# A change to a kernel

A Trainium2 kernel in raw Bass. Each change is traced through the code before it is run; then its result is given, and at the end why.

## The inputs

From the reference program:

~~~python
kernel_name = 'mk_adj_preln_d4_adj_128_f2ca2a'
~~~

The reference program's inputs, by name, type and shape:

~~~text
x: float32 [64, 256, 128]
adj: float32 [64, 256, 256]
L0_gnn_W: float32 [128, 128]
L0_gnn_b: float32 [128]
L1_gnn_att_w: float32 [256]
L1_gnn_att_b: float32 []
L2_gnn_W1: float32 [256, 128]
L2_gnn_b1: float32 [128]
L2_gnn_g1: float32 [128]
L2_gnn_be1: float32 [128]
L2_gnn_W2: float32 [256, 128]
L2_gnn_b2: float32 [128]
L2_gnn_g2: float32 [128]
L2_gnn_be2: float32 [128]
L3_gnn_ws0: float32 [128, 128]
L3_gnn_bs0: float32 [128]
L3_gnn_wd0: float32 [128, 128]
L3_gnn_bd0: float32 [128]
L3_gnn_wn0: float32 [128, 128]
L3_gnn_bn0: float32 [128]
L3_gnn_wu0: float32 [384, 128]
L3_gnn_bu0: float32 [128]
L3_gnn_ws1: float32 [128, 128]
L3_gnn_bs1: float32 [128]
L3_gnn_wd1: float32 [128, 128]
L3_gnn_bd1: float32 [128]
L3_gnn_wn1: float32 [128, 128]
L3_gnn_bn1: float32 [128]
L3_gnn_wu1: float32 [384, 128]
L3_gnn_bu1: float32 [128]
L3_gnn_ws2: float32 [256, 128]
L3_gnn_bs2: float32 [128]
L3_gnn_wd2: float32 [256, 128]
L3_gnn_bd2: float32 [128]
L3_gnn_wn2: float32 [256, 128]
L3_gnn_bn2: float32 [128]
L3_gnn_wu2: float32 [384, 128]
L3_gnn_bu2: float32 [128]
L3_gnn_ws3: float32 [384, 128]
L3_gnn_bs3: float32 [128]
L3_gnn_wd3: float32 [384, 128]
L3_gnn_bd3: float32 [128]
L3_gnn_wn3: float32 [384, 128]
L3_gnn_bn3: float32 [128]
L3_gnn_wu3: float32 [384, 128]
L3_gnn_bu3: float32 [128]
~~~

## The kernel

This version passes the check below. Parts that the changes do not touch are left out, as marked.

~~~python
from contextlib import ExitStack
import concourse.bass as bass
from concourse import mybir
P = 128
ALU = mybir.AluOpType
ACT = mybir.ActivationFunctionType
AX = mybir.AxisListType
F32 = mybir.dt.float32
BF16 = mybir.dt.bfloat16
I32 = mybir.dt.int32
U32 = mybir.dt.uint32
B, N, D = 64, 256, 128
NB = N // P
GB = 4
GROUPS = B // GB
# ... lines 16 to 21 left out
    def sb(self, name, shape, dtype=F32):
        return self.stack.enter_context(self.nc.sbuf_tensor(self.prefix + name, shape, dtype))
    def psum(self, name, shape, dtype=F32):
        return self.stack.enter_context(self.nc.psum_tensor(self.prefix + name, shape, dtype))
    def sem(self, name):
        return self.stack.enter_context(self.nc.semaphore(self.prefix + name))
def prepare(nc, w, keep):
    with ExitStack() as stack:
# ... lines 30 to 40 left out
        loaded, consts, turned, copied, folded, kept, widened, biased, stored = (
            s.sem(n) for n in ("loaded", "consts", "turned", "copied", "folded", "kept", "widened", "biased", "stored"))
# ... lines 43 to 51 left out
        def _(sp):
            n = 0
            def load(dst, src):
                sp.dma_start(dst, src).then_inc(loaded, 16)
# ... lines 56 to 75 left out
            sp.wait_ge(loaded, 16 * n)
            sp.sem_inc(stored, 1)
        ident, neg_half = keep["ident"], keep["neg_half"]
        @block.gpsimd
        def _(pool):
            nc.gpsimd.memset(ident[:], 0.0).then_inc(consts, 1)
# ... lines 82 to 90 left out
        def _(pe):
            pe.wait_ge(stored, 1)
            pe.wait_ge(consts, 4)
            def turn(i):
                if i >= 2:
                    pe.wait_ge(copied, i - 1)
                nc.tensor.transpose(ps_turn[i % 2][:, 0:P], raw[:, i, :], ident[:]).then_inc(turned, 1)
# ... lines 98 to 116 left out
        def _(act):
            for i in range(len(tiles)):
                act.wait_ge(turned, i + 1)
                if i >= 2:
                    act.wait_ge(folded, i - 1)
                nc.scalar.activation(rawT[:, i % 2, :], ps_turn[i % 2][:, 0:P], ACT.Copy).then_inc(copied, 1)
        @block.vector
        def _(dve):
            dve.wait_ge(stored, 1)
# ... lines 126 to 155 left out
RANKS = 21
SLOTS = N + 8
# ... lines 158 to 164 stand in the diff
def of(b):
    return slice(b * NB, (b + 1) * NB)
class Plan:
    def __init__(self, nc, start):
        self.nc, self.at, self.number = nc, start, 0
    def take(self, size):
        first = self.at
        self.at += -(-size // 32) * 32
        return first
    def view(self, name, shape, first, dtype=F32):
        return self.nc.alloc_sbuf_tensor_at("v_" + name, shape, dtype, offset=first)
    def sb(self, name, shape, dtype=F32):
        size = 2 if dtype == BF16 else 4
        for n in shape[1:]:
            size *= n
        return self.view(name, shape, self.take(size), dtype)
def network(nc, w, keep, out):
    with ExitStack() as stack:
        s = Scope(nc, stack, "n_")
        ident, neg_half, bc = keep["ident"], keep["neg_half"], keep["broadcast"]
        plan = Plan(nc, keep["free_from"])
# ... lines 186 to 188 left out
        adj_x = plan.sb("adj_x", [P, UNITS, N])
        adj_l3 = plan.sb("adj_l3", [P, GB, NB, N])
# ... lines 191 to 197 stand in the diff
        own = plan.sb("own", [P, UNITS, D])
        hT2 = plan.sb("hT2", [P, GB, N])
        h3 = plan.sb("h3", [P, GB, NB, D])
        W1c, b1c = keep["W1"], bc["L2_gnn_b1"]
# ... lines 202 to 208 stand in the diff
        normed = plan.sb("normed", [P, UNITS, D])
        hn = plan.sb("hn", [P, UNITS, D])
# ... lines 211 to 226 left out
        onehot = plan.view("onehot", [P, 2, NB, UNITS * P], at, BF16)
# ... lines 228 to 231 left out
        diag = [plan.view(f"diag{i}", [P, UNITS, D], at + i * UNITS * D * 4) for i in range(2)]
# ... lines 233 to 260 left out
        n_slots = plan.sb("n_slots", [1, GROUPS], I32)
# ... lines 262 to 279 left out
        names = ("consts", "w1_ready",
# ... lines 281 to 286 left out
                 "u_clipped", "artanh_ready", "sigmoid_ready", "gated", "c_ready", "s_made", "s_read", "norm2_ready",
                 "norm1_ready", "targ_ready", "th_ready", "x1_ready",
# ... lines 289 to 302 stand in the diff
        x_stored = [s.sem(f"x_stored{b}") for b in range(GB)]
        bank_a = s.psum("bank_a", [P, 2, 512])
# ... lines 305 to 311 stand in the diff
        ps_m = [t[:].rearrange("p c (u d) -> p (c u) d", d=D) for t in (bank_b, bank_c)]
        ps_s = [bank_b[:, 0], bank_b[:, 1], bank_a[:, 0], bank_a[:, 1]]
        ps_l3 = [bank_c[:, i].rearrange("p (k n) -> p k n", k=NB) for i in range(2)]
# ... lines 315 to 320 stand in the diff
        def node_terms(b):
            return ps_m[1 - b // 2][:, (b % 2) * 4:(b % 2) * 4 + 4].rearrange("p (k t) d -> p k t d", t=2)
        def wide(t):
            return t[:].rearrange("p (a d) -> p a d", a=1).broadcast_to((P, UNITS, D))
        @block.sync
        def _(sp):
            def load(dst, z, done):
                for b in range(GB):
                    sp.dma_start(dst(b), w["adj"][bass.ds(z * GB + b, 1)].rearrange(
# ... lines 330 to 332 left out
            def load_x(z):
                sp.wait_ge(sem["var0_ready"], z)
                sp.sem_inc(keep["held"], 1)
                sp.dma_start(ring[:, bass.ds((z % RING) * GB, GB)], w["x"][bass.ds(z * GB, GB)].rearrange(
                    "b (k p) d -> p b k d", p=P)).then_inc(x_in, 16)
            def load_extract(a):
# ... lines 339 to 349 stand in the diff
                    sp.wait_ge(sem["signed"], (g + 3) * (2 * UNITS))
                    sp.sem_inc(keep["held"], 1)
                    sp.wait_ge(sem["adj_turned"], (g + 3) * GB)
                    sp.sem_inc(keep["held"], 1)
                    load_l0(g + 3)
                if l3:
                    for b in range(GB):
                        sp.wait_ge(sem["x_ready"], (g - 1) * GB + (b + 1))
                        sp.sem_inc(keep["held"], 1)
                        sp.dma_start(out[bass.ds((g - 1) * GB + b, 1)].rearrange("b (k p) d -> p (b k) d", p=P),
                                     xout[:, b, :, 0]).then_inc(x_stored[b], 16)
                    if refill:
                        sp.wait_ge(sem["f_made"], g * (4 * GB))
                        sp.sem_inc(keep["held"], 1)
                        load_l3(g)
                if l0:
                    load_x(g + 3)
            load_l0(0)
            sp.dma_start(ring[:, 0:GB], w["x"][0:GB].rearrange("b (k p) d -> p b k d", p=P)).then_inc(x_in, 16)
            load_extract(0)
            load_l3(0)
            sp.wait_ge(sem["degree_ready"], 1)
            sp.wait_ge(sem["signed"], 2 * UNITS)
            sp.wait_ge(sem["adj_turned"], GB)
# ... lines 374 to 386 stand in the diff
        def _(pool):
            nc.gpsimd.memset(half[:], 0.5)
            nc.gpsimd.memset(cols[:], 0.0)
            nc.gpsimd.memset(ident16[:], 0.0)
            nc.gpsimd.memset(zero16[:], 0.0)
            nc.gpsimd.iota(node_of[:], [[P, NB]], base=0, channel_multiplier=1, allow_small_or_imprecise_dtypes=True)
# ... lines 393 to 395 left out
            nc.gpsimd.affine_select(out=ident16[:], in_=ident16[:], compare_op=ALU.not_equal, fill=1.0, base=0,
                                    pattern=[[-1, P]], channel_multiplier=1)
# ... lines 398 to 404 stand in the diff
            def layer0_powers(z_):
                pool.wait_ge(sem["var0_ready"], z_ + 1)
# ... lines 407 to 422 left out
            def slots(g):
                pool.wait_ge(sem["slots_ready"], g + 1)
                n = pool.value_load(n_slots[0:1, bass.ds(g, 1)], min_val=7, max_val=N)
                pairs = pool.snap((n + 1) // 2)
                before = pool.snap(count)
                def shift(par, steps, half_):
                    units = slice(half_ * HALF, (half_ + 1) * HALF)
# ... lines 430 to 460 stand in the diff
                    done = pool.snap(a * GB)
                    pool.wait_ge(sem["pc_ready"], a + 1)
# ... lines 463 to 478 left out
                if l1:
                    if u:
                        pool.wait_ge(sem["agg_done"], g + 1)
                        pool.sem_inc(keep["held"], 1)
# ... lines 483 to 494 left out
                if u:
                    pool.wait_ge(sem["mv3_ready"], g + 1)
                    pool.sem_inc(keep["held"], 1)
# ... lines 498 to 509 left out
            mix(-1, l3=False, u=False)
            slots(0)
            mix(0, l3=False)
            with pool.Fori(1, GROUPS - 2) as g:
                slots(g)
                mix(g)
            slots(GROUPS - 2)
            mix(GROUPS - 2, l0=False)
            slots(GROUPS - 1)
            mix(GROUPS - 1, l1=False, l0=False)
            mix(GROUPS, l1=False, l0=False, u=False)
        @block.scalar
        def _(act):
            count = act.alloc_register("before_act")
            n_pairs = act.alloc_register("pairs_act")
            kept = act.alloc_register("chunks_act")
            act.sem_inc(sem["msg_ready"], 6)
            act.sem_inc(sem["diag_ready"], 1)
            act.sem_inc(sem["index_kept"], 1)
            act.reg_mov(count, 0)
            act.reg_mov(kept, 0)
            def count_signs(z_, u):
                if u >= 1:
                    act.wait_ge(sem["signed"], (z_ * UNITS + (u - 1)) * 2 + 2)
                where = bass.ds(z_ * UNITS + u, 1)
# ... lines 535 to 539 left out
            def layer0_degrees(z_):
# ... lines 541 to 549 left out
                act.sem_inc(sem["degree_ready"], 1)
            def layer0_keep_adjT(z_, b):
                act.wait_ge(sem["adj_turned"], z_ * GB + (b + 1))
                nc.scalar.activation(adjT[:, b].rearrange("p k n -> p (k n)"), bank_a[:, b % 2], ACT.Copy)\
                    .then_inc(sem["adjT_kept"], 1)
            def layer0_keep_sums(z_):
                for i in range(2):
                    act.wait_ge(sem["sum_made"], z_ * GB + (2 * i + 2))
                    nc.scalar.activation(sumT[:, 2 * i:2 * i + 2], bank_a[:, i].rearrange("p (b n) -> p b n", b=2),
                                         ACT.Copy).then_inc(sem["sum_kept"], 1)
# ... lines 560 to 563 left out
            def squares(t, b):
# ... lines 565 to 574 left out
                nc.scalar.activation(adjT3[:, b], ps_l3[b % 2], ACT.Copy).then_inc(sem["adjT3_kept"], 1)
            def keep_sd(t, l, b):
# ... lines 577 to 579 left out
                nc.scalar.activation(sd[:, b], ps_l3[b % 2], ACT.Copy).then_inc(sem["sd_kept"], 1)
            def keep_f(t, l, b):
                act.wait_ge(sem["f_made"], t * (4 * GB) + (l * GB + b + 1))
                nc.scalar.activation(fT[:, b, L3_SLOT[l + 1]], ps_f[b % 2], ACT.Tanh,
                                     bias=keep["l3_c"][:, l:l + 1]).then_inc(sem["f_kept"], 1)
# ... lines 585 to 593 stand in the diff
                act.reg_mov(n_pairs, (n + 1) // 2)
            def keep_index():
                chunks = act.snap((act.snap(n_pairs) * 2 + P + 2) // P)
# ... lines 597 to 612 stand in the diff
                    act.wait_ge(sem["m_made"], done + (b + 1))
                    nc.scalar.activation(parts[:, of(b), 0], node_terms(b)[:, :, 0], ACT.Copy).then_inc(sem["hi_ready"], 1)
                def keep_mid(b):
                    act.wait_ge(sem["rest_ready"], done + (b + 1))
                    nc.scalar.activation(parts[:, of(b), 1], m[:, of(b)], ACT.Copy).then_inc(sem["mid_ready"], 1)
# ... lines 618 to 630 left out
            def slots(g):
                pairs = act.snap(n_pairs)
                before = act.snap(count)
                def gelu(par, steps, half_):
                    units = slice(half_ * HALF, (half_ + 1) * HALF)
                    act.wait_ge(sem["z_ready"], steps * 2 + (half_ + 1))
                    act.wait_ge(sem["summed"], steps * 2 + (half_ + 1))
# ... lines 638 to 651 stand in the diff
                        for half_ in range(2):
                            act.wait_ge(sem["z_made"], step * 2 + (half_ + 1))
# ... lines 654 to 660 stand in the diff
                        slot = act.snap(i * 2 + par)
                        act_step(par, act.snap(before + slot), slot)
                act.reg_add(count, count, pairs * 2)
                after = act.snap(count)
                gelu(0, act.snap(after - 1), 1)
# ... lines 666 to 672 stand in the diff
                    act.wait_ge(sem["cols_turned"], a * 2 + (i + 1))
                    for q in range(4):
                        ins = nc.scalar.activation(rows[0:RANKS, 2 * i:2 * i + 2, q],
                                                   bank_a[32 * q:32 * q + RANKS, i].rearrange("p (b n) -> p b n", b=2), ACT.Copy)
                    ins.then_inc(sem["rows_kept"], 1)
                def sigmoid(b):
                    act.wait_ge(sem["gate_made"], a * GB + (b + 1))
                    nc.scalar.activation(gate[:, b], bank_a[:, b % 2], ACT.Sigmoid).then_inc(sem["sigmoid_ready"], 1)
# ... lines 681 to 683 left out
                if l3:
                    for i in range(2):
                        act.wait_ge(sem["h3_turned"], t * 2 + (i + 1))
                        nc.scalar.activation(fT[:, 2 * i:2 * i + 2, 0], bank_c[:, i].rearrange("p (b n) -> p b n", b=2),
                                             ACT.Copy).then_inc(sem["h3_kept"], 1)
                if l1:
                    for i in range(2):
                        act.wait_ge(sem["h_turned"], a * GB + (2 * i + 2))
                        nc.scalar.activation(hT[:, 2 * i:2 * i + 2], bank_a[:, i].rearrange("p (b n) -> p b n", b=2),
                                             ACT.Copy).then_inc(sem["hT_kept"], 1)
                if u:
                    act.wait_ge(sem["agg_done"], g + 1)
                    nc.scalar.activation(aggT[:], ps_agg, ACT.Copy).then_inc(sem["agg_kept"], 1)
# ... lines 697 to 778 left out
                if l0:
                    signs_of(range(4, UNITS))
# ... lines 781 to 787 stand in the diff
                act.preload_act_table_set(GELU_TABLES)
                if l1:
                    start_slots(a, act.snap(count))
# ... lines 791 to 798 left out
            mix(-1, l3=False, u=False)
            slots(0)
            mix(0, l3=False)
            with act.Fori(1, GROUPS - 2) as g:
                slots(g)
                mix(g)
            slots(GROUPS - 2)
            mix(GROUPS - 2, l0=False)
            slots(GROUPS - 1)
            mix(GROUPS - 1, l1=False, l0=False)
            mix(GROUPS, l1=False, l0=False, u=False)
        @block.vector
        def _(dve):
# ... lines 812 to 815 left out
            v.memset(value[:], 0.0)
# ... lines 817 to 824 left out
            count = dve.alloc_register("before_dve")
            dve.sem_inc(sem["z_made"], 2)
            dve.reg_mov(count, 0)
            def nodes(z_):
                first = dve.snap((z_ % RING) * GB)
                return ring[:, bass.ds(first, GB)].rearrange("p b k d -> p (b k) d")
            def split(first):
                two = slice(first, first + 2)
# ... lines 833 to 845 left out
            def layer0_stats(z_):
                dve.wait_ge(x_in, z_ * 16 + 16)
                dve.sem_inc(keep["held"], 1)
# ... lines 849 to 878 left out
            def layer0_moved(z_):
# ... lines 880 to 885 left out
                dve.sem_inc(keep["held"], 1)
# ... lines 887 to 894 left out
            def needed_slots(a):
                dve.wait_ge(sem["signed"], a * (2 * UNITS) + 2 * UNITS)
                group = bass.ds(a * UNITS, UNITS)
# ... lines 898 to 902 left out
            def keep_slots(a):
# ... lines 904 to 906 left out
                v.tensor_scalar(n_slots[0:1, bass.ds(a, 1)], needed_g[:], 7.0, float(N), ALU.max, ALU.min)
                dve.drain().then_inc(sem["slots_ready"], 1)
            def take_slots(a, part_, between=None):
# ... lines 910 to 914 left out
                dve.sem_inc(keep["held"], 1)
                n = dve.value_load(n_slots[0:1, bass.ds(a, 1)], min_val=7, max_val=N)
                full = dve.snap(((n + 1) // 2 * 2 + 10) // 8 - 1)
                def eight(r, more):
# ... lines 919 to 923 left out
                    v.tensor_copy(value[:, these, bass.ds(r * 8, 8)], top[:, these])
# ... lines 925 to 928 left out
                    v.tensor_copy(index[:, these, bass.ds(r * 8, 8)], top_at[:, these])
# ... lines 930 to 933 left out
                with dve.Fori(1, full) as r:
# ... lines 935 to 946 left out
            def split_nodes(a):
                for b in range(GB):
                    dve.wait_ge(sem["hi_ready"], a * GB + (b + 1))
                    v.tensor_tensor(m[:, of(b)], node_terms(b)[:, :, 0], parts[:, of(b), 0],
                                    ALU.subtract).then_inc(sem["rest_ready"], 1)
# ... lines 952 to 960 stand in the diff
                pairs = dve.snap((n + 1) // 2)
                before = dve.snap(count)
                def normalise(par, half_):
                    for u in range(half_ * HALF, (half_ + 1) * HALF):
                        ins = v.scalar_tensor_tensor(z[par][:, u], ps_m[par][:, u], prstd[:, u:u + 1],
                                                     bc["L2_gnn_g1"][:], ALU.mult, ALU.mult)
                    ins.then_inc(sem["z_made"], 1)
                def dve_step(par, step, first=False):
                    for half_ in range(2):
                        dve.wait_ge(sem["gathered"], (step + g) * 2 + (half_ + 1))
                        for two in range(half_ * (HALF // 2), (half_ + 1) * (HALF // 2)):
                            ins = v.bn_stats(pstats[:, par, two].rearrange("p u c -> p (u c)"),
                                             ps_m[par][:, 2 * two:2 * two + 2].rearrange("p u d -> p d u"))
                        ins.then_inc(sem["stats_done"], 1)
                        if not first:
                            dve.wait_ge(sem["prstd_ready"], step + 1)
                            dve.wait_ge(sem["msg_ready"], step * 2 + (half_ + 1))
                            normalise(1 - par, half_)
                    dve.wait_ge(sem["stats_done"], step * 2 + 2)
                    v.tensor_scalar(pvar[:].rearrange("p (q u) -> p q u", u=2), pstats[:, par, :, :, 2], 1.0 / D, LN_EPS,
                                    ALU.mult, ALU.add).then_inc(sem["pvar_ready"], 1)
                    pick(dve.snap(step + g * 2 + 2), par)
                dve_step(0, before, first=True)
                dve_step(1, dve.snap(before + 1))
                with dve.Fori(1, pairs) as i:
                    for par in range(2):
                        dve_step(par, dve.snap(before + (i * 2 + par)))
                dve.reg_add(count, count, pairs * 2)
                after = dve.snap(count)
                dve.wait_ge(sem["gathered"], (after + g) * 2 + 2)
                for half_ in range(2):
                    dve.wait_ge(sem["prstd_ready"], after + 1)
                    dve.wait_ge(sem["msg_ready"], after * 2 + (half_ + 1))
                    normalise(1, half_)
            def mix(g, l1=True, l0=True, l3=True, u=True):
# ... lines 996 to 1056 left out
                def update_x():
# ... lines 1058 to 1061 left out
                    dve.sem_inc(keep["held"], 1)
# ... lines 1063 to 1112 left out
                def tangents():
# ... lines 1114 to 1138 left out
                    ins.then_inc(sem["s_read"], 1)
# ... lines 1140 to 1179 left out
                def store_output(b):
                    dve.wait_ge(sem["f_turned"], t * GB + (b + 1))
                    first = dve.snap((t % RING) * GB + b)
# ... lines 1183 to 1245 left out
                if l1:
                    move()
                    after = dve.snap(count)
                    first_ahead = dve.snap(after + a * 2)
# ... lines 1250 to 1253 left out
                if l1:
                    normalise_nodes(a)
                    pick(first_ahead, 0)
# ... lines 1257 to 1264 left out
                if l1:
                    pick(first_ahead + 1, 1)
            for piece in (layer0_stats, layer0_eps, layer0_normed, layer0_scaled, layer0_z, layer0_moved, layer0_variance):
                piece(0)
            mix(-1, l3=False, u=False)
            slots(0)
            mix(0, l3=False)
            with dve.Fori(1, GROUPS - 2) as g:
                slots(g)
                mix(g)
            slots(GROUPS - 2)
            mix(GROUPS - 2, l0=False)
            slots(GROUPS - 1)
            mix(GROUPS - 1, l1=False, l0=False)
            mix(GROUPS, l1=False, l0=False, u=False)
        @block.tensor
        def _(pe):
            pe.wait_ge(sem["consts"], 1)
            pe.wait_ge(sem["w1_ready"], 1)
            count = pe.alloc_register("before_pe")
            n_pairs = pe.alloc_register("pairs_pe")
            turned = pe.alloc_register("chunks_pe")
            pe.sem_inc(sem["summed"], 6)
            pe.reg_mov(count, 0)
            pe.reg_mov(turned, 0)
            def layer0_turn(z_, b):
# ... lines 1291 to 1293 left out
                for ki in range(NB):
                    for kj in range(NB):
                        ins = nc.tensor.transpose(bank_a[:, b % 2, kj * N + ki * P:kj * N + (ki + 1) * P],
                                                  adj_l0[:, b * NB + ki, kj * P:(kj + 1) * P], ident[:])
# ... lines 1298 to 1304 left out
            def layer0_out(z_, b):
                pe.wait_ge(sem["sum_kept"], z_ * 2 + (b // 2 + 1))
                for k in range(NB):
# ... lines 1308 to 1319 stand in the diff
                pairs = pe.snap(n_pairs)
                before = pe.snap(count)
                def gather(par, number, half_):
                    pe.wait_ge(sem["seeded"], number * 2 + (half_ + 1))
                    for u in range(half_ * HALF, (half_ + 1) * HALF):
                        b = u // NB
                        for k in range(NB):
                            for t in range(3):
                                ins = nc.tensor.matmul(ps_m[par][:, u], onehot[:, par, k, u * P:(u + 1) * P],
                                                       parts[:, b * NB + k, t], start=False, stop=False,
                                                       skip_group_check=True)
                    ins.then_inc(sem["gathered"], 1)
# ... lines 1332 to 1339 stand in the diff
                    ins.then_inc(sem["summed"], 1)
                first_ahead = pe.snap(before + g * 2)
                pe.wait_ge(sem["parts_ready"], g * GB + GB)
# ... lines 1343 to 1356 stand in the diff
                            aggregate(par, pe.snap(step - 1), half_)
                pe_step(0, before, 0, first=True)
                pe_step(1, pe.snap(before + 1), 1, second=True)
                with pe.Fori(1, pairs) as i:
                    for par in range(2):
                        slot = pe.snap(i * 2 + par)
                        pe_step(par, pe.snap(before + slot), slot)
                pe.reg_add(count, count, pairs * 2)
                after = pe.snap(count)
                for par in range(2):
                    for half_ in range(2):
                        aggregate(par, pe.snap(after + par - 1), half_)
                for b in range(2):
                    ins = nc.tensor.matmul(bank_d[:, b], zero16[:, 0:P], zero16[:], start=False, stop=True, skip_group_check=True)
                ins.then_inc(sem["agg_done"], 1)
            def mix(g, l1=True, l0=True, l3=True, u=True):
                a, z_, t = g + 1, g + 2, g - 1
                after = pe.snap(count)
                def turn_features():
                    for b in range(GB):
                        for k in range(NB):
                            ins = nc.tensor.transpose(bank_c[:, b // 2, (b % 2) * N + k * P:(b % 2) * N + (k + 1) * P],
                                                      h3[:, b, k], ident[:])
                        if b % 2:
                            ins.then_inc(sem["h3_turned"], 1)
                def turn_adjacency(b):
# ... lines 1383 to 1387 left out
                    for kr in range(NB):
                        for kc in range(NB):
                            ins = nc.tensor.transpose(ps_l3[b % 2][:, kc, kr * P:(kr + 1) * P], adj_l3[:, b, kr, kc * P:(kc + 1) * P],
                                                      ident[:])
                    ins.then_inc(sem["adj3_turned"], 1)
                def spread_norms(b):
# ... lines 1394 to 1396 left out
                    for q in range(2):
                        for k in range(NB):
                            ins = nc.tensor.transpose(ps_norms[b % 2][:, q, k * P:(k + 1) * P],
                                                      inv[:, b, q, k:k + 1].broadcast_to((P, P)), ident[:])
# ... lines 1401 to 1434 left out
                def turn_output(b):
# ... lines 1436 to 1438 left out
                    for k in range(NB):
                        ins = nc.tensor.transpose(ps_out[b % 2][:, k * P:(k + 1) * P],
                                                  fT[:, b, L3_SLOT[4], k * P:(k + 1) * P], ident[:])
                    ins.then_inc(sem["f_turned"], 1)
                def update():
                    pe.wait_ge(sem["agg_kept"], g + 1)
                    for i in range(UNITS):
                        b, k = divmod(i, NB)
                        nc.tensor.matmul(flat_agg[:, i * P:(i + 1) * P], hT2[:, b, k * P:(k + 1) * P], keep["W2"][:, 0],
                                         start=True, stop=False)
                        ins = nc.tensor.matmul(flat_agg[:, i * P:(i + 1) * P], aggT[:, b, k * P:(k + 1) * P], keep["W2"][:, 1],
# ... lines 1450 to 1458 stand in the diff
                            ins = nc.tensor.transpose(quarter(b)[:, k * P:(k + 1) * P], h[:, b * NB + k, 0:D], ident[:])
                        ins.then_inc(sem["h_turned"], 1)
                def attention():
                    if u:
                        pe.wait_ge(sem["z_made"], after * 2 + 2)
# ... lines 1464 to 1471 left out
                    nc.tensor.transpose(bank_b[0:1, 1, 0:P], needed_p[:], ident[:]).then_inc(sem["needed_turned"], 1)
                def turn_cols():
                    pe.wait_ge(sem["cols_ready"], a + 1)
                    for b in range(GB):
                        for k in range(NB):
                            ins = nc.tensor.transpose(quarter(b)[:, k * P:(k + 1) * P],
                                                      cols[:, b * NB + k].rearrange("p q c -> p (q c)"), ident[:])
                        if b % 2:
                            ins.then_inc(sem["cols_turned"], 1)
                def gate_logits(b):
# ... lines 1482 to 1484 left out
                    for kj in range(NB):
                        ins = nc.tensor.matmul(bank_a[:, b % 2, kj * N:(kj + 1) * N], rows[0:RANKS, b, 2, kj * P:(kj + 1) * P],
# ... lines 1487 to 1499 left out
                def support(b):
                    if b < 2:
                        pe.wait_ge(sem["index_kept"], pe.snap(turned) + 1)
# ... lines 1503 to 1513 left out
                def load_slots():
                    pe.wait_ge(sem["slots_ready"], a + 1)
                    n = pe.value_load(n_slots[0:1, bass.ds(a, 1)], min_val=7, max_val=N)
                    pe.reg_mov(n_pairs, (n + 1) // 2)
                def turn_index():
                    pe.wait_ge(sem["pair_read"], a * GB + GB)
                    pe.wait_ge(sem["index_ready"], a + 1)
                    chunks = pe.snap((pe.snap(n_pairs) * 2 + P + 2) // P)
                    first = pe.snap(turned)
                    with pe.Fori(0, chunks) as c:
                        pe.wait_ge(sem["index_kept"], first + c + 1)
                        for i in range(UNITS):
                            ins = nc.tensor.matmul(ps_index[:, i * P:(i + 1) * P], index[:, i, bass.ds(c * P, P)], ident16[:],
# ... lines 1527 to 1544 stand in the diff
                    pe.wait_ge(sem["h2_kept"], a + 1)
                    if l3:
                        pe.wait_ge(sem["sd_kept"], (t + 1) * (4 * GB))
# ... lines 1548 to 1561 left out
                if u or l3:
                    pe.wait_ge(sem["z_made"], after * 2 + 2)
# ... lines 1564 to 1639 left out
                    for b in range(GB):
                        support(b)
# ... lines 1642 to 1649 stand in the diff
                if l1:
                    start_slots()
# ... lines 1652 to 1665 left out
            mix(-1, l3=False, u=False)
            slots(0)
            mix(0, l3=False)
            with pe.Fori(1, GROUPS - 2) as g:
                slots(g)
                mix(g)
            slots(GROUPS - 2)
            mix(GROUPS - 2, l0=False)
            slots(GROUPS - 1)
            mix(GROUPS - 1, l1=False, l0=False)
            mix(GROUPS, l1=False, l0=False, u=False)
def build(nc, w, out):
    with ExitStack() as stack:
# ... lines 1679 to 1681 left out
        keep = {
            "ident": s.sb("ident", [P, P]), "neg_half": s.sb("neg_half", [P, 16]),
            "ones16": s.sb("ones16", [P, P], BF16),
            "broadcast": bc,
            "held": s.sem("held"),
# ... lines 1687 to 1697 left out
def kernel(**inputs):
# ... lines 1699 to 1703 left out
    for name in INPUTS:
# ... lines 1705 to 1708 left out
        w[name] = nc.dram_tensor("in_" + name, a.shape, mybir.dt.from_np(a.dtype), kind="ExternalInput").ap()
# ... lines 1710 to 1712 left out
~~~

## The check

Each version is built for the chip and then run in the instruction-level simulator with its race detector on. The run must end, and the outputs must be finite and agree with the reference within bounds. A version can fail by a data race, a semaphore race, a deadlock, NaN or inf, wrong values, a read of memory that it has not written, or a refusal by the build. The simulator fills memory that was never written with NaN and refuses most reads of bytes that still belong to an earlier tile.

## Change 1, to the kernel above

~~~diff
--- before.py
+++ after.py
@@ -158,7 +158,6 @@
 CHUNKS = -(-SLOTS // P)
 UNITS = GB * NB
 HALF = UNITS // 2
-BY_ACT = 6
 LOWEST = -3.4028235e38
 RING = 4
 L3_SLOT = (0, 1, 2, 2, 2)
@@ -191,7 +190,7 @@
         cols = plan.sb("cols", [P, UNITS, 4, 32])
         sign_sums = plan.sb("sign_sums", [P, 2, B * NB])
         value = plan.sb("value", [P, UNITS, SLOTS])
-        indexT = plan.sb("indexT", [P, CHUNKS, UNITS * P], BF16)
+        indexT = plan.sb("indexT", [P, UNITS * P], BF16)
         at = plan.take(UNITS * 3 * P * 2)
         parts = plan.view("parts", [P, UNITS, 3, D], at, BF16)
         index = plan.view("index", [P, UNITS, CHUNKS * P], at, BF16)
@@ -202,7 +201,7 @@
         ident16 = plan.sb("ident16", [P, P], BF16)
         zero16 = plan.sb("zero16", [P, 4 * P], BF16)
         node_of = plan.sb("node_of", [P, NB])
-        spread = plan.sb("spread", [P, UNITS * P], BF16)
+        spread = plan.sb("spread", [P, 2, UNITS * P], BF16)
         junk = plan.sb("junk", [P, 2, N], BF16)
         signs = junk
         junk3 = plan.sb("junk3", [P, 2, N], BF16)
@@ -289,14 +288,16 @@
                  "index_cleared", "needed_ready", "needed_turned", "slots_ready", "index_ready", "index_turned", "index_kept",
                  "nvar_ready", "nrstd_ready", "normed_ready", "h2_turned", "h2_kept", "m_made", "own_ready", "hi_ready",
                  "rest_ready", "mid_ready", "parts_ready", "bits_set", "seeded",
-                 "spread_made", "spread_kept", "onehot_ready", "gathered", "stats_done", "pvar_ready", "prstd_ready",
-                 "diag_ready", "diag2_ready", "summed", "z_made", "z_ready", "msg_ready", "agg_done", "agg_kept",
+                 "onehot_ready", "gathered", "stats_done", "pvar_ready", "prstd_ready",
+                 "diag_ready", "summed", "z_made", "z_ready", "msg_ready", "agg_done", "agg_kept",
                  "upd_made", "upd_read", "upd_var_ready", "upd_rstd_ready", "upd_scaled", "upd_shifted", "x2_ready",
                  "mv3_ready", "var3_ready", "rstd3_ready", "h3_ready", "h3_turned", "h3_kept", "adj3_turned",
                  "adjT3_kept", "row_squared", "col_squared", "summed3", "clamped3", "inv_ready", "norms_spread",
                  "scaled3", "sd_made", "sd_kept", "f_made", "f_kept", "f_turned", "x_ready")
         sem = {n: s.sem(n) for n in names}
         x_in = s.sem("x_in")
+        index_stored = s.sem("index_stored")
+        spread_in = [s.sem(f"spread_in{i}") for i in range(2)]
         adj_in = [s.sem(f"adj_in{b}") for b in range(GB)]
         adjx_in = [s.sem(f"adjx_in{b}") for b in range(GB)]
         adj3_in = [s.sem(f"adj3_in{b}") for b in range(GB)]
@@ -305,7 +306,6 @@
         bank_b = s.psum("bank_b", [P, 2, 512])
         bank_c = s.psum("bank_c", [P, 2, 512])
         bank_d = s.psum("bank_d", [P, 2, 512])
-        ps_spread = bank_a[:].rearrange("p c n -> p (c n)")
         flat_agg = bank_d[:].rearrange("p c n -> p (c n)")
         ps_agg = flat_agg.rearrange("p (b n) -> p b n", b=GB)
         ps_index = bank_b[:].rearrange("p c n -> p (c n)")
@@ -315,6 +315,7 @@
         ps_norms = [bank_d[:, i].rearrange("p (k n) -> p k n", k=NB) for i in range(2)]
         ps_f = [bank_d[:, i, 0:N] for i in range(2)]
         ps_out = [bank_d[:, i, N:2 * N] for i in range(2)]
+        slot_rows = nc.dram_tensor("slot_rows", (CHUNKS * P, UNITS * P), BF16, kind="Internal").ap()
         block = stack.enter_context(nc.Block())
         def quarter(b):
             return bank_a[:, b // 2, (b % 2) * N:(b % 2) * N + N]
@@ -339,11 +340,49 @@
                 load(lambda b: adj_x[:, of(b)], a, adjx_in)
             def load_l3(t):
                 load(lambda b: adj_l3[:, b], t, adj3_in)
-            def mix(g, extract=True, l0=True, l3=True, refill=True):
+            n_pairs = sp.alloc_register("pairs_sp")
+            count = sp.alloc_register("before_sp")
+            stored = sp.alloc_register("chunks_sp")
+            sp.reg_mov(count, 0)
+            sp.reg_mov(stored, 0)
+            sp.sem_inc(index_stored, 16)
+            def spread_out(slot, par):
+                sp.dma_start(spread[:, par], slot_rows[bass.ds(slot, 1)].broadcast_to((P, UNITS * P)))\
+                    .then_inc(spread_in[par], 16)
+            def first_spreads(a):
+                sp.wait_ge(sem["slots_ready"], a + 1)
+                sp.sem_inc(keep["held"], 1)
+                n = sp.value_load(n_slots[0:1, bass.ds(a, 1)], min_val=7, max_val=N)
+                sp.reg_mov(n_pairs, (n + 1) // 2)
+                chunks = sp.snap((sp.snap(n_pairs) * 2 + P + 2) // P)
+                first = sp.snap(stored)
+                with sp.Fori(0, chunks) as c:
+                    sp.wait_ge(sem["index_kept"], first + c + 1)
+                    sp.sem_inc(keep["held"], 1)
+                    sp.dma_start(slot_rows[bass.ds(c * P, P)], indexT[:]).then_inc(index_stored, 16)
+                sp.reg_add(stored, stored, chunks)
+                sp.wait_ge(index_stored, sp.snap(stored) * 16 + 16)
+                sp.sem_inc(keep["held"], 1)
+                sp.wait_ge(sem["onehot_ready"], sp.snap(count) + (a * 2 + 1))
+                sp.sem_inc(keep["held"], 1)
+                for par in range(2):
+                    spread_out(par, par)
+            def slots(a):
+                pairs = sp.snap(n_pairs)
+                before = sp.snap(sp.snap(count) + a * 2)
+                with sp.Fori(1, pairs + 1) as i:
+                    for par in range(2):
+                        sp.wait_ge(sem["onehot_ready"], before + (i * 2 + par))
+                        sp.sem_inc(keep["held"], 1)
+                        spread_out(i * 2 + par, par)
+                sp.reg_add(count, count, pairs * 2)
+            def mix(g, extract=True, l0=True, l3=True, refill=True, l1=True):
                 if extract:
                     sp.wait_ge(sem["index_ready"], g + 2)
                     sp.sem_inc(keep["held"], 1)
                     load_extract(g + 2)
+                if l1:
+                    first_spreads(g + 1)
                 if l0:
                     sp.wait_ge(sem["degree_ready"], g + 3)
                     sp.sem_inc(keep["held"], 1)
@@ -374,13 +413,18 @@
             load_l0(1)
             load_x(1)
             mix(-1, l3=False)
+            slots(0)
             mix(0, l3=False)
+            slots(1)
             with sp.Fori(1, GROUPS - 3) as g:
                 mix(g)
+                slots(g + 1)
             mix(GROUPS - 3, l0=False)
+            slots(GROUPS - 2)
             mix(GROUPS - 2, extract=False, l0=False)
-            mix(GROUPS - 1, extract=False, l0=False)
-            mix(GROUPS, extract=False, l0=False, refill=False)
+            slots(GROUPS - 1)
+            mix(GROUPS - 1, extract=False, l0=False, l1=False)
+            mix(GROUPS, extract=False, l0=False, refill=False, l1=False)
             for b in range(GB):
                 sp.wait_ge(x_stored[b], 16 * GROUPS)
         @block.gpsimd
@@ -398,7 +442,6 @@
             pool.drain().then_inc(sem["consts"], 1)
             minus_half = neg_half[:, 0:UNITS]
             count = pool.alloc_register("before_pool")
-            pool.sem_inc(sem["diag2_ready"], 1)
             pool.sem_inc(sem["prstd_ready"], 1)
             pool.sem_inc(sem["z_ready"], 2)
             pool.reg_mov(count, 0)
@@ -430,31 +473,22 @@
                     pool.wait_ge(sem["z_made"], steps * 2 + (half_ + 1))
                     nc.gpsimd.tensor_tensor(z[par][:, units], z[par][:, units], wide(bc["L2_gnn_be1"])[:, units],
                                             ALU.add).then_inc(sem["z_ready"], 1)
-                def diagonals(par, steps, slot):
-                    pool.wait_ge(sem["summed"], steps * 2 + 2)
-                    for u in range(BY_ACT, UNITS):
-                        ins = nc.gpsimd.tensor_tensor(diag[par][:, u], ident[:],
-                                                      value[:, u, bass.ds(slot, 1)].broadcast_to((P, P)), ALU.mult)
-                    ins.then_inc(sem["diag2_ready"], 1)
-                def pool_step(par, step, slot, first=False):
+                def pool_step(par, step, first=False):
                     if not first:
                         shift(1 - par, step, 0)
                     pool.wait_ge(sem["pvar_ready"], step + 1)
                     nc.gpsimd.tensor_tensor(prstd[:], pvar[:], minus_half, ALU.pow).then_inc(sem["prstd_ready"], 1)
                     if not first:
                         shift(1 - par, step, 1)
-                        diagonals(1 - par, step, slot - 1)
-                pool_step(0, before, 0, first=True)
-                pool_step(1, pool.snap(before + 1), 1)
+                pool_step(0, before, first=True)
+                pool_step(1, pool.snap(before + 1))
                 with pool.Fori(1, pairs) as i:
                     for par in range(2):
-                        slot = pool.snap(i * 2 + par)
-                        pool_step(par, pool.snap(before + slot), slot)
+                        pool_step(par, pool.snap(before + (i * 2 + par)))
                 pool.reg_add(count, count, pairs * 2)
                 after = pool.snap(count)
                 shift(1, after, 0)
                 shift(1, after, 1)
-                diagonals(1, after, pool.snap(pairs * 2 - 1))
             def mix(g, l1=True, l0=True, l3=True, u=True):
                 a, z_, t = g + 1, g + 2, g - 1
                 if l1:
@@ -585,9 +619,6 @@
             def seed(par, half_):
                 units = slice(half_ * HALF, (half_ + 1) * HALF)
                 nc.scalar.activation(ps_m[par][:, units], own[:, units], ACT.Copy).then_inc(sem["seeded"], 1)
-            def keep_spread(g, ahead):
-                act.wait_ge(sem["spread_made"], ahead + (g + 1))
-                nc.scalar.activation(spread[:], ps_spread, ACT.Copy).then_inc(sem["spread_kept"], 1)
             def load_slots(a):
                 act.wait_ge(sem["slots_ready"], a + 1)
                 n = act.value_load(n_slots[0:1, bass.ds(a, 1)], min_val=7, max_val=N)
@@ -597,16 +628,13 @@
                 first = act.snap(kept)
                 with act.Fori(0, chunks) as c:
                     act.wait_ge(sem["index_turned"], first + c + 1)
-                    nc.scalar.activation(indexT[:, bass.ds(c, 1)].rearrange("p a n -> p (a n)"), ps_index,
-                                         ACT.Copy).then_inc(sem["index_kept"], 1)
+                    act.wait_ge(index_stored, (first + c) * 16 + 16)
+                    nc.scalar.activation(indexT[:], ps_index, ACT.Copy).then_inc(sem["index_kept"], 1)
                 act.reg_add(kept, kept, chunks)
             def start_slots(g, before):
-                first_ahead = act.snap(before + g * 2)
                 act.wait_ge(sem["h2_turned"], g + 1)
                 nc.scalar.activation(hT2[:], ps_m[0].rearrange("p (b k) d -> p b (k d)", b=GB), ACT.Relu)\
                     .then_inc(sem["h2_kept"], 1)
-                act.wait_ge(sem["onehot_ready"], first_ahead + 1)
-                keep_spread(g, first_ahead + 1)
             def split_m(a):
                 done = act.snap(a * GB)
                 def keep_hi(b):
@@ -638,14 +666,11 @@
                     nc.scalar.activation(msg[par][:, units], z[par][:, units], ACT.Gelu).then_inc(sem["msg_ready"], 1)
                 def diagonals(par, steps, slot):
                     act.wait_ge(sem["summed"], steps * 2 + 2)
-                    for u in range(BY_ACT):
+                    for u in range(UNITS):
                         ins = nc.scalar.activation(diag[par][:, u], ident[:], ACT.Copy,
                                                    scale=value[:, u, bass.ds(slot, 1)])
                     ins.then_inc(sem["diag_ready"], 1)
                 def act_step(par, step, slot, first=False, second=False):
-                    ahead = act.snap(step + g * 2 + 2)
-                    act.wait_ge(sem["onehot_ready"], ahead)
-                    keep_spread(g, ahead)
                     if not (first or second):
                         gelu(par, act.snap(step - 1), 1)
                     if not first:
@@ -654,7 +679,6 @@
                             seed(1 - par, half_)
                         gelu(1 - par, step, 0)
                         diagonals(1 - par, step, slot - 1)
-                act_step(0, before, 0, first=True)
                 act_step(1, act.snap(before + 1), 1, second=True)
                 with act.Fori(1, pairs) as i:
                     for par in range(2):
@@ -666,7 +690,6 @@
                 gelu(1, after, 0)
                 diagonals(1, after, act.snap(pairs * 2 - 1))
                 gelu(1, after, 1)
-                act.wait_ge(sem["onehot_ready"], after + (g * 2 + 2))
             def mix(g, l1=True, l0=True, l3=True, u=True):
                 a, z_, t = g + 1, g + 2, g - 1
                 def keep_rows(i):
@@ -781,7 +804,6 @@
                 if l1:
                     act.wait_ge(sem["targ_ready"], a + 1)
                     nc.scalar.activation(small["th"][:], small["targ"][:], ACT.Tanh).then_inc(sem["th_ready"], 1)
-                    keep_spread(a, act.snap(act.snap(count) + a * 2))
                 if l3:
                     for b in range(GB):
                         keep_f(t, 3, b)
@@ -952,9 +974,9 @@
                     v.tensor_tensor(own[:, of(b)], node_terms(b)[:, :, 1], b1c[:].rearrange(
                         "p (a d) -> p a d", a=1).broadcast_to((P, NB, D)), ALU.add).then_inc(sem["own_ready"], 1)
             def pick(ahead, par):
-                dve.wait_ge(sem["spread_kept"], ahead + 1)
+                dve.wait_ge(spread_in[par], (ahead + (2 - par)) * 8)
                 for k in range(NB):
-                    ins = v.tensor_scalar(onehot[:, par, k], spread[:], node_of[:, k:k + 1], None, ALU.is_equal)
+                    ins = v.tensor_scalar(onehot[:, par, k], spread[:, par], node_of[:, k:k + 1], None, ALU.is_equal)
                 ins.then_inc(sem["onehot_ready"], 1)
             def slots(g):
                 n = dve.value_load(n_slots[0:1, bass.ds(g, 1)], min_val=7, max_val=N)
@@ -1308,12 +1330,6 @@
                     ins = nc.tensor.matmul(quarter(b)[:, k * P:(k + 1) * P], sumT[:, b, k * P:(k + 1) * P], keep["W0"][:],
                                            start=True, stop=True)
                 ins.then_inc(sem["out_made"], 1)
-            def spread_out(slot):
-                for c in range(2):
-                    ins = nc.tensor.matmul(bank_a[:, c], ident16[:, bass.ds(slot % P, 1)].broadcast_to((P, P)),
-                                           indexT[:, bass.ds(slot // P, 1), c * 512:(c + 1) * 512].rearrange("p a n -> p (a n)"),
-                                           start=True, stop=True)
-                ins.then_inc(sem["spread_made"], 1)
             def slots(g):
                 for b in range(2):
                     nc.tensor.matmul(bank_d[:, b], zero16[:, 0:P], zero16[:], start=True, stop=False, skip_group_check=True)
@@ -1332,8 +1348,6 @@
                 def aggregate(par, steps, half_):
                     pe.wait_ge(sem["msg_ready"], steps * 2 + (half_ + 5))
                     pe.wait_ge(sem["diag_ready"], steps + 1)
-                    if half_ == 1:
-                        pe.wait_ge(sem["diag2_ready"], steps + 1)
                     for u in range(half_ * HALF, (half_ + 1) * HALF):
                         ins = nc.tensor.matmul(ps_agg[:, u // NB, (u % NB) * P:(u % NB + 1) * P], msg[par][:, u], diag[par][:, u],
                                                start=False, stop=False, skip_group_check=True)
@@ -1343,14 +1357,10 @@
                 pe.wait_ge(sem["onehot_ready"], first_ahead + 1)
                 for half_ in range(2):
                     gather(0, pe.snap(before + g), half_)
-                pe.wait_ge(sem["spread_kept"], first_ahead + 2)
-                spread_out(2)
                 def pe_step(par, step, slot, first=False, second=False):
                     ahead = pe.snap(step + g * 2 + 2)
                     pe.wait_ge(sem["onehot_ready"], ahead)
                     gather(1 - par, pe.snap(step + g + 1), 0)
-                    pe.wait_ge(sem["spread_kept"], ahead + 1)
-                    spread_out(slot + 3)
                     gather(1 - par, pe.snap(step + g + 1), 1)
                     if not (first or second):
                         for half_ in range(2):
@@ -1450,9 +1460,6 @@
                                                start=False, stop=True)
                     ins.then_inc(sem["upd_made"], 1)
                 def turn_h():
-                    if u:
-                        pe.wait_ge(sem["spread_kept"], after + (g + 1) * 2)
-                        pe.wait_ge(sem["spread_made"], after + (g + 1) * 3)
                     for b in range(GB):
                         pe.wait_ge(sem["h_ready"], a * GB + (b + 1))
                         for k in range(NB):
@@ -1527,18 +1534,12 @@
                                                    start=True, stop=True)
                         ins.then_inc(sem["index_turned"], 1)
                     pe.reg_add(turned, turned, chunks)
-                def first_spread():
-                    pe.wait_ge(sem["s_read"], a + 1)
-                    pe.wait_ge(sem["index_kept"], pe.snap(turned) + 1)
-                    spread_out(0)
                 def start_slots():
                     first_ahead = pe.snap(after + a * 2)
                     pe.wait_ge(sem["normed_ready"], a + 1)
                     for i in range(UNITS):
                         ins = nc.tensor.transpose(ps_m[0][:, i], normed[:, i], ident[:])
                     ins.then_inc(sem["h2_turned"], 1)
-                    pe.wait_ge(sem["spread_kept"], first_ahead + 1)
-                    spread_out(1)
                     if l3:
                         turn_output(0)
                         turn_output(1)
@@ -1642,8 +1643,6 @@
                 if l3:
                     l3_sd(3, 2)
                     l3_sd(3, 3)
-                if l1:
-                    first_spread()
                 if l3:
                     for b in range(GB):
                         l3_f(3, b)
~~~

### Trace

1. The hunks in order.
 - `BY_ACT` goes.
 - `indexT` shrinks to one chunk; `spread` grows to two parities.
 - Semaphores `spread_made`, `spread_kept`, `diag2_ready` go; `index_stored` and `spread_in[0..1]` arrive.
 - `ps_spread` (bank_a) goes; DRAM `slot_rows` arrives.
 - SP gains `first_spreads`, `slots`, three registers and a new `mix` schedule.
 - Pool loses its diagonals and the slot argument.
 - ACT loses `keep_spread`, stores one index chunk at a time behind `index_stored`, and makes all eight diagonals.
 - DVE `pick` waits on `spread_in[par]` and reads `spread[:, par]`.
 - PE loses `spread_out`, `first_spread`, their waits, and the `diag2_ready` wait.

2. Space and operands. `indexT` was CHUNKS = ceil(264/128) = 3 chunks of 1024 bf16, 6144 bytes; it is now 2048. `spread` goes from 2048 to 4096. The total falls by 2048 bytes. The DMAs touch only SBUF and DRAM, and a DMA source may repeat, so the broadcast of one DRAM row to 128 partitions is legal in that respect. The 128-partition destination has no partition step outside dim 0. Nothing is refused here on the printed lines.

3. Counts of `spread_in`. In group 0 `pick(0, 0)` waits (0+2)*8 = 16, and `pick(1, 1)` waits (1+1)*8 = 16. At step 0, `pick(2, 0)` waits 32; at step 1, `pick(3, 1)` waits 32. With pairs = 65 the last ones are ahead 130 and 131, both waiting 1056 = 66*16. SP issues one initial copy per parity and 65 in `slots`, also 66. For group 1 `count` is 130 and the two extra picks make ahead 132, so parity 0 waits 1072 = 67*16. The multiplier 8 is right because each parity sees half the slots.

4. Is a spread buffer overwritten under a pick? In `slots`, i=1, par=0 waits `onehot_ready` >= before+2; slot 0 was the first pick, so its read is over. Par=1 waits before+3, past the pick of slot 1. A middle trip i=30, par 0 waits before+60, and slot 58 was pick number 59. The last, i=65, par 1, waits before+131, the pick of slot 130, whose copy SP issued just before. Each parity has one DMA in flight. This loop closes by itself.

5. Diagonals. ACT now writes `for u in range(UNITS)` and signals `diag_ready`; PE's `aggregate` waits `diag_ready` at steps+1 in both halves. The `summed` wait at steps*2+2 still protects the old buffer. The lost `diag2_ready` covered only units 6 and 7, now ACT's. This closes. The removed `act_step(0, ...)` had only spread work: with `first=True` it skipped everything else.

6. The index hand-off is next. ACT begins with `act.sem_inc(sem["index_kept"], 1)`, which the diff leaves in place. SP waits `sp.wait_ge(sem["index_kept"], first + c + 1)`. At group 0, c=0, `stored` is 0, so the wait is for 1. Is that the first copy by ACT, or the opening credit?

7. PE settles the meaning. Before writing chunk c into `ps_index`, it waits `index_kept` >= first+c+1, which for c=0 must pass before ACT has kept anything. The old `first_spread` waited `turned + 1` after `turned` had gained all the chunks, so the credit is part of the count. After chunk 0 the value is 2. SP's wait for 1 is met by the credit alone.

8. Does another SP wait cover it? SP first waits `slots_ready` >= 1, which `keep_slots` gives after writing `n_slots`. It does not report that ACT has written `indexT`: PE's `turn_index` additionally needs `index_ready`, and ACT then needs `index_turned`. So `sp.dma_start(slot_rows[...], indexT[:])` can start before ACT's `nc.scalar.activation(indexT[:], ps_index, ACT.Copy)`.

9. Does ACT wait for that DMA instead? ACT waits `index_stored` >= (0+0)*16+16 = 16. SP's opening `sp.sem_inc(index_stored, 16)` meets it, so the chunk 0 DMA need not have completed. The read and ACT's write of `indexT` are unordered in both directions. The Trainium skill says a DMA's data is known complete only with its full increment; here ACT does not require that increment. This is a data race on `indexT`, and chunk 0 may also carry bytes ACT has never written. If there is a second chunk, SP waits for 2, which says chunk 0 is kept rather than chunk 1, so the shift persists.

10. The next wait after the store loop: `sp.wait_ge(index_stored, stored*16+16)` counts the opening 16 and all stores, so it closes the DRAM write before the row reads. Then comes `sp.wait_ge(sem["onehot_ready"], sp.snap(count) + (a * 2 + 1))`, which is 1 for group 0.

11. Can `onehot_ready` be 1 there? The printed increment is in `pick`. The first pick waits `spread_in[0]` >= 16, which only the `spread_out(0, 0)` after this SP wait can supply. An unseen opening credit is tested against the passing code: PE waits `onehot_ready` >= first_ahead+1 before `gather(0, ...)`, and old ACT waited first_ahead+1 before overwriting the single `spread`. With a credit both could pass without the first pick, so the count has none. SP and DVE therefore wait on each other in group 0, and everything behind them stops.

12. Remaining places. Removing bank_a's spread matmuls removes a writer and a reader of that bank; `turn_h` loses only `spread_kept` and `spread_made` waits, which concerned that use. `first_ahead` in PE's `start_slots` becomes unused, which is harmless. Whether the other bank_a users need more is in omitted lines.

13. Weighing. Two faults are established. The `indexT` store is released one count early, and the first spread copy waits for a pick that needs it. The former is met earlier on SP: the DMA is issued, ACT later writes the same bytes with no ordering edge, and the index path can get that far without the blocked pick. The race detector should therefore report the `indexT` pair before the stall ends the run. A report of the unwritten read, or the deadlock itself, is the nearest alternative. The forecast is a data race on `indexT`.

Verdict before the run: it fails with a data race (chance of passing: 2 in 100).

### Result

The version read memory that it had not written, or went out of bounds.

~~~text
RuntimeError: Attempt to read data for sbuf tensor v_indexT_403 (id: 41) accessed memory that's uninitialized
~~~

## Trying a fix

Steps 6 to 8 found the fault that the message names: `v_indexT_403` is `indexT`, read uninitialized by SP's store because `first + c + 1` is met by ACT's credit. The wait must include ACT's copy of chunk c. Step 11's `onehot_ready` wait has the same slip, one too high, and is mended too.

~~~diff
--- before.py
+++ after.py
@@ -358,5 +358,5 @@
                 first = sp.snap(stored)
                 with sp.Fori(0, chunks) as c:
-                    sp.wait_ge(sem["index_kept"], first + c + 1)
+                    sp.wait_ge(sem["index_kept"], first + c + 2)
                     sp.sem_inc(keep["held"], 1)
                     sp.dma_start(slot_rows[bass.ds(c * P, P)], indexT[:]).then_inc(index_stored, 16)
@@ -364,5 +364,5 @@
                 sp.wait_ge(index_stored, sp.snap(stored) * 16 + 16)
                 sp.sem_inc(keep["held"], 1)
-                sp.wait_ge(sem["onehot_ready"], sp.snap(count) + (a * 2 + 1))
+                sp.wait_ge(sem["onehot_ready"], sp.snap(count) + a * 2)
                 sp.sem_inc(keep["held"], 1)
                 for par in range(2):
~~~

For chunk 0 SP waits for 2, the credit plus ACT's copy, and ACT's next copy waits for that store. The first spreads wait for 0 picks in group 0 and, with 65 pairs, 132 in group 1, exactly those already made. No space changes. The main risk is a second fault in left-out lines: the removed bank_a waits, or units 6 and 7 of `diag` moving from Pool to ACT. SP's later loads also sit behind `first_spreads`. A pass is somewhat likelier than not. Chance of passing: 62 in 100.

The patched version passed the check.

The patched version passed, so the two waits together suffice; it was not run on a chip. It cures the fault. The two slips are not the same, as the try had it: the `index_kept` wait left out the opening credit and asked for one too few, while `onehot_ready` has no credit and its wait asked for one too many. The `index_kept` count is needed for the read that the message reports. The lowered `onehot_ready` count was never tested alone, and no run showed that deadlock; it rests on the printed counts. The patch gives up no part of the change, and the bank_a and `diag` risks named in the forecast did not show.

## Why change 1 failed

The rule comes from the code: a count with an opening credit stands one above the number of chunks kept, so a consumer of chunk `first + c` has to ask for `first + c + 2`. Before the change these lines were protected otherwise: PE's `first_spread` read `indexT` only after `index_kept` had reached `turned + 1`, with `turned` already holding all the chunks.

SP's other waits in `mix(-1)` before the store, `index_ready` >= 1 (by `extract`) and `slots_ready` >= 1, do not report a write of `indexT` either.

A chip would be harmed too (not run): stale bytes could go into `slot_rows`, with no error at that point. The run would then stop at the `onehot_ready` wait that follows, by the printed code.

The trace in hindsight. Steps 6 to 8 found the cause, though step 8 missed that SP itself waits `index_ready` >= 1 in `mix(-1)` before `first_spreads(0)`; that wait does not cover the read either, since ACT's copy comes after it. Step 13 went wrong: it ranked "a data race on `indexT`" first, assuming the DMA and ACT's write would meet as a racing pair. Step 9 had noted "bytes ACT has never written" but called it a possibility. After `index_ready`, SP's store has no wait left that depends on ACT, while ACT's first write still needs PE's matmuls and `index_turned`, so in group 0 the read can come before the first write; the run shows that it did, and no later write is needed for it to be refused.

Step 11's deadlock is real by the printed code but no run shows it, since the read error ended the first run and the patch mended both waits at once. It is also not confined to group 0: with pairs = 65, group 0 has 132 picks, and group 1 waits for 130 + 3 = 133, again a pick that needs the copy behind it. The patched version asks for `sp.snap(count) + a * 2`, which is 132 there and 0 in group 0. The other counts in steps 2 to 4 hold.

To carry over. When a new consumer waits on an existing semaphore, add the opening credit to its count; if the wait can be met before the producer's first write, forecast an uninitialised read ahead of a race.
